# A change to a kernel

A Trainium2 kernel in Tile. Each change is traced through the code before it is run; then its result is given, and at the end why.

## The inputs

From the reference program:

~~~python
kernel_name = 'mk_conv_seq_d4_conv_nchw512_2cd87b'
~~~

The reference program's inputs, by name, type and shape:

~~~text
x: float32 [4, 512, 32, 32]
L0_conv_Wp: float32 [1536, 512]
L0_conv_bp: float32 [1536]
L0_conv_Wo: float32 [512, 512]
L0_conv_bo: float32 [512]
L1_conv_wq: float32 [64, 512]
L1_conv_bq: float32 [64]
L1_conv_wk: float32 [64, 512]
L1_conv_bk: float32 [64]
L1_conv_wv: float32 [512, 512]
L1_conv_bv: float32 [512]
L1_conv_gamma: float32 [1]
L2_conv_norm_w: float32 [512]
L2_conv_w_qkv: float32 [1536, 512]
L2_conv_b_qkv: float32 [1536]
L2_conv_w_proj: float32 [512, 512]
L2_conv_b_proj: float32 [512]
L3_conv_norm_w: float32 [512]
L3_conv_norm_b: float32 [512]
L3_conv_qkv_w: float32 [1536, 512]
L3_conv_qkv_b: float32 [1536]
L3_conv_proj_w: float32 [512, 512]
L3_conv_proj_b: float32 [512]
~~~

## The kernel

This version passes the check below. Parts that the changes do not touch are left out, as marked.

~~~python
import itertools
from contextlib import ExitStack, nullcontext
import numpy as np
import concourse.bacc as bacc
import concourse.bass as bass
import concourse.tile as tile
from concourse import mybir
from concourse._compat import with_exitstack
from concourse.bass_utils import run_bass_kernel_spmd
from concourse.masks import make_identity
F32 = mybir.dt.float32
AF = mybir.ActivationFunctionType
ALU = mybir.AluOpType
AX = mybir.AxisListType
P = 128
B = 4
C = 512
S = 1024
NC = C // P
NT = S // P
TB = 512
NTB = S // TB
QT = TB // P
M = 64
GROUP = 16
LIMIT = 1e18
COLS = [
# ... lines 28 to 37 left out
COL = {}
for _name, _n in COLS:
    COL[_name] = sum(n for _, n in COLS[: len(COL)])
NCOLS = sum(n for _, n in COLS)
@with_exitstack
def general_path(ctx: ExitStack, tc: tile.TileContext, d: dict, out: bass.AP):
    nc = tc.nc
    const = ctx.enter_context(tc.tile_pool(name="const", bufs=1))
    xpool = ctx.enter_context(tc.tile_pool(name="xpool", bufs=1))
    wpool = ctx.enter_context(tc.tile_pool(name="wpool", bufs=1))
    work = ctx.enter_context(tc.tile_pool(name="work", bufs=1))
    small = ctx.enter_context(tc.tile_pool(name="small", bufs=4))
    PSUM = bass.MemoryType.PSUM
    ps_acc = ctx.enter_context(tc.tile_pool(name="ps_acc", bufs=2, space=PSUM))
    ps_sc = ctx.enter_context(tc.tile_pool(name="ps_sc", bufs=2, space=PSUM))
    ps_tr = ctx.enter_context(tc.tile_pool(name="ps_tr", bufs=2, space=PSUM))
    def acc_tile():
        return ps_acc.tile([P, TB], F32, tag="acc", name="acc")
    def load_wqkv(src, split=False):
        t = wpool.tile([P, NC, 3 * C], F32, tag="wqkv", name="wqkv")
        v = src.rearrange("(c p) o -> p c o", p=P)
        if split:
            return t, v
        nc.sync.dma_start(t, v)
        return t
    def load_wo(src):
        t = wpool.tile([P, NC, C], F32, tag="wo", name="wo")
        nc.sync.dma_start(t, src.rearrange("(c p) o -> p c o", p=P))
        return t
    xs = [xpool.tile([P, NC, S], F32, tag=f"x{b}", name=f"x{b}") for b in range(B)]
    xin = d["x"].rearrange("b (c p) s -> b p c s", p=P)
    xout = out.rearrange("b (c p) s -> b p c s", p=P)
    cols = const.tile([P, NCOLS], F32, name="cols")
# ... lines 71 to 78 left out
    wqk1 = work.tile([P, NC, 2 * M], F32, tag="xn", bufs=2, name="wqk1")
    nc.sync.dma_start(wqk1, d["wqk1"].rearrange("(c p) o -> p c o", p=P))
    wv1 = work.tile([P, NC, C], F32, tag="xn", bufs=2, name="wv1")
    nc.sync.dma_start(wv1, d["wv1"].rearrange("(c p) o -> p c o", p=P))
    bq1 = const.tile([M, 1], F32, name="bq1")
    nc.sync.dma_start(bq1, d["bq1"])
    bk1 = const.tile([P, M], F32, name="bk1")
    nc.sync.dma_start(bk1, d["bk1"].partition_broadcast(P))
    gamma = const.tile([P, 1], F32, name="gamma")
    nc.sync.dma_start(gamma, d["gamma"].partition_broadcast(P))
    ident = const.tile([P, P], F32, name="ident")
    make_identity(nc, ident)
    ones = const.tile([P, P], F32, name="ones")
    nc.vector.memset(ones, 1.0)
    eps = const.tile([P, 1], F32, name="eps")
    nc.vector.memset(eps, 1e-5)
    gmat = const.tile([P, P // GROUP, GROUP], F32, name="gmat")
# ... lines 96 to 104 left out
    def col(name, c, p0=0, p1=P):
        return cols[p0:p1, COL[name] + c : COL[name] + c + 1]
    def project_qkv(wqkv, bias, scale, src):
        q = work.tile([P, NC, S], F32, tag="q", name="q")
        k = work.tile([P, NC, S], F32, tag="k", name="k")
        v = work.tile([P, NT, C], F32, tag="v", name="v")
        for tb in range(NTB):
# ... lines 112 to 139 left out
    def attention(b, q, k, v, heads, bias, wo, bo, hooks, last):
# ... lines 141 to 145 left out
        def head_rows(h):
            if hd >= P:
                return [h * nk + i for i in range(nk)], 0, P
            per = P // hd
            return [h // per], (h % per) * hd, (h % per + 1) * hd
        def scores(i):
            qb, h, t = items[i]
            chunks, p0, p1 = head_rows(h)
            ps = ps_sc.tile([P, S], F32, tag="sc", name="sc")
# ... lines 155 to 162 left out
            nmax = small.tile([P, 1], F32, tag="nmax", name="nmax")
            nc.vector.tensor_reduce(nmax, ps, AX.X, ALU.max, negate=True)
            pr = work.tile([P, S], F32, tag="pr", bufs=2, name="pr")
            rs = small.tile([P, 1], F32, tag="rs", name="rs")
            nc.scalar.activation(pr, ps, AF.Exp, bias=nmax, accum_out=rs)
            ri = small.tile([P, 1], F32, tag="ri", name="ri")
# ... lines 169 to 171 left out
        def transposes(i):
            qb, h, t = items[i]
            if t == 0:
                pts[qb, h] = [
                    work.tile([P, NT // 2, TB], F32, tag="pt", bufs=3, name="pt") for _ in range(2)
                ]
            pr = probs.pop(i)
            for half in range(2):
                ps = ps_tr.tile([P, NT // 2, P], F32, tag="tr", name="tr")
# ... lines 181 to 187 left out
        def values(qb, h):
            pt = pts.pop((qb, h))
            if h == 0:
                ots[qb] = work.tile([P, NC, TB], F32, tag="ot", name="ot")
# ... lines 192 to 220 left out
        while i < n + 2 or due:
# ... lines 222 to 234 left out
            i += 1
    def attention_layer(wqkv, wo, bias, bo, heads, norm=None, after_qkv=None, last=False):
        scale = float(C // heads) ** -0.5
        steps = NTB * heads * QT
        ready = {}
        def normed(b, tb):
            ready[b, tb] = norm(b, tb)
# ... lines 242 to 260 left out
    bv1 = work.tile([P, C], F32, tag="pr", bufs=2, name="bv1")
    nc.sync.dma_start(bv1, d["bv1"].partition_broadcast(P))
    def softplus(z, e, u, l):
        nc.vector.scalar_tensor_tensor(e, z, -1.0, z, ALU.mult, ALU.min)
        nc.scalar.activation(e, e, AF.Exp)
        nc.vector.tensor_scalar(u, e, 1.0, None, ALU.add)
        nc.scalar.activation(l, u, AF.Ln)
        nc.vector.scalar_tensor_tensor(u, u, 1.0, e, ALU.subtract, ALU.subtract)
        nc.vector.tensor_tensor(l, l, u, ALU.subtract)
        nc.vector.scalar_tensor_tensor(z, z, 0.0, l, ALU.max, ALU.add)
    def linear_attention(b):
        x = xs[b]
        qbuf = work.tile([P, NC, S], F32, tag="q", name="qbuf")
        qf = qbuf[:M, 0, :]
        for tb in range(NTB):
# ... lines 276 to 283 left out
        kbuf = work.tile([P, 4, NT, M], F32, tag="k", name="kbuf")
        kf = kbuf[:, 0]
        ps = acc_tile()
# ... lines 287 to 295 left out
        v = work.tile([P, NT, C], F32, tag="v", name="v1")
# ... lines 297 to 304 left out
        gate = small.tile([P, NC], F32, tag="gate", name="gate")
        gsum = small.tile([P, NC], F32, tag="gsum", name="gsum")
# ... lines 307 to 310 left out
        kv = work.tile([M, C], F32, tag="pt", bufs=3, name="kv")
        ps = acc_tile()
# ... lines 313 to 317 left out
        ksum = small.tile([M, M], F32, tag="ksum", bufs=2, name="ksum")
        ps = acc_tile()
# ... lines 320 to 324 left out
        for tb in range(NTB):
# ... lines 326 to 328 left out
            rd = work.tile([M, TB], F32, tag="pt", bufs=3, name="rd")
# ... lines 330 to 340 left out
    def layer_norm(b, tb):
        x = xs[b][:, :, bass.ts(tb, TB)]
        xn = work.tile([P, NC, TB], F32, tag="xn", bufs=2, name="ln")
        mean = acc_tile()
        for c in range(NC):
            nc.tensor.matmul(mean, lhsT=ones, rhs=x[:, c, :], start=(c == 0), stop=(c == NC - 1))
        for c in range(NC):
            nc.vector.scalar_tensor_tensor(
                xn[:, c, :], mean, -1.0 / C, x[:, c, :], ALU.mult, ALU.add
            )
        var = acc_tile()
        for c in range(NC):
            sq = work.tile([P, TB], F32, tag="sq", bufs=2, name="sq")
            nc.scalar.activation(sq, xn[:, c, :], AF.Square)
            nc.tensor.matmul(var, lhsT=ones, rhs=sq, start=(c == 0), stop=(c == NC - 1))
        rstd = work.tile([P, TB], F32, tag="sq", bufs=2, name="rstd")
        nc.scalar.activation(rstd, var, AF.Sqrt, bias=eps, scale=1.0 / C)
        nc.vector.reciprocal(rstd, rstd)
        for c in range(NC):
            nc.vector.scalar_tensor_tensor(
                xn[:, c, :], xn[:, c, :], col("nw2", c), rstd, ALU.mult, ALU.mult
            )
        return xn
# ... lines 364 to 369 left out
    def group_norm(b, tb):
        x = xs[b]
        if tb == 0:
            stats = small.tile([P, NC, NTB, nc.vector.BN_STATS_DIM], F32, tag="st", bufs=1, name="st")
            mv = small.tile([P, NC, 2], F32, tag="mv", bufs=1, name="mv")
# ... lines 375 to 383 left out
            gs = small.tile([P, NC, 2], F32, tag="gs", bufs=1, name="gs")
            nc.vector.tensor_copy(gs.rearrange("p c s -> p (c s)"), ps[:, : 2 * NC])
            gm, gv = gs[:, :, 0], gs[:, :, 1]
            dm = small.tile([P, NC], F32, tag="dm", bufs=1, name="dm")
# ... lines 388 to 391 left out
            a = small.tile([P, NC], F32, tag="ga", bufs=2, name="ga")
            sh = small.tile([P, NC], F32, tag="gb", bufs=2, name="gb")
            nc.vector.tensor_tensor(a, ps[:, :NC], gv, ALU.add)
            nc.scalar.activation(a, a, AF.Sqrt, bias=eps)
            nc.vector.reciprocal(a, a)
            nc.vector.tensor_tensor(a, a, cols[:, COL["nw3"] : COL["nw3"] + NC], ALU.mult)
            nc.vector.tensor_tensor(sh, gm, a, ALU.mult)
# ... lines 399 to 401 left out
        xn = work.tile([P, NC, TB], F32, tag="xn", bufs=2, name="gn")
# ... lines 403 to 411 left out
def plain_path(ctx: ExitStack, tc: tile.TileContext, d: dict, out: bass.AP, count):
    nc = tc.nc
    const = ctx.enter_context(tc.tile_pool(name="const", bufs=1))
    xpool = ctx.enter_context(tc.tile_pool(name="xpool", bufs=1))
    wpool = ctx.enter_context(tc.tile_pool(name="wpool", bufs=1))
    work = ctx.enter_context(tc.tile_pool(name="work", bufs=1))
    small = ctx.enter_context(tc.tile_pool(name="small", bufs=2))
    PSUM = bass.MemoryType.PSUM
    dram = ctx.enter_context(tc.tile_pool(name="dram", bufs=1, space=bass.MemoryType.DRAM))
    ps_acc = ctx.enter_context(tc.tile_pool(name="ps_acc", bufs=4, space=PSUM))
    ps_sc = ctx.enter_context(tc.tile_pool(name="ps_sc", bufs=2, space=PSUM))
    def acc_tile():
        return ps_acc.tile([P, TB], F32, tag="acc", name="acc")
    def two_tile(name):
        return ps_sc.tile([P, 2, TB], F32, tag="sc", name=name)
    def row_tile(name):
        return work.tile([P, TB], F32, tag="row", bufs=3, name=name)
    def pt_tile(name):
        return work.tile([P, 2, TB], F32, tag="pt", bufs=4, name=name)
    def sum_tile(name):
        return work.tile([P, 2, TB], F32, tag="sum", bufs=2, name=name)
    def many_tile(name):
        return work.tile([P, NC, TB], F32, tag="many", name=name)
    def v_tiles():
        return [work.tile([P, 2, C], F32, tag=f"v{i}", name=f"v{i}") for i in range(NT // 2)]
    def q_tiles():
        return [chunks_tile(f"q{tb}", f"q{tb}") for tb in range(NTB)]
    def chunks_tile(tag, name, bufs=1):
        return work.tile([P, NC, TB], F32, tag=tag, bufs=bufs, name=name)
    def load_wqkv(src):
        t = wpool.tile([P, NC, 3 * C], F32, tag="wqkv", name="wqkv")
        nc.sync.dma_start(t, src.rearrange("(c p) o -> p c o", p=P))
        return t
    def load_wo(src):
        t = wpool.tile([P, NC, C], F32, tag="wo", name="wo")
        nc.sync.dma_start(t, src.rearrange("(c p) o -> p c o", p=P))
        return t
    def load_bias(bv, wo, tiles, row=None):
        w = wo.rearrange("(c p) i -> p c i", p=P)
        if row is None:
            row = row_tile("bv")
        nc.sync.dma_start(row, bv.partition_broadcast(P))
        for i, t in enumerate(tiles):
            nc.sync.dma_start(t, w[:, 2 * i : 2 * i + 2, :])
        return row, tiles
    def weighted_bias(name, loaded):
        row, tiles = loaded
        bo = small.tile([P, NC], F32, tag=name, bufs=1, name=name)
        for c in range(NC):
            w = tiles[c // 2][:, c % 2, :]
            nc.vector.scalar_tensor_tensor(
                w, w, 1.0, row, ALU.mult, ALU.mult, accum_out=bo[:, c : c + 1]
            )
        if name in COL:
            nc.vector.tensor_tensor(bo, bo, cols[:, COL[name] : COL[name] + NC], ALU.add)
        return bo
    xs, homes = {}, {}
    def x_tile(b):
        xs[b] = xpool.tile([P, NC, S], F32, tag="x", bufs=2, name=f"x{b}")
        return xs[b]
    def away(b):
        homes[b] = dram.tile([P, NC, S], F32, tag=f"home{b}", bufs=1, name=f"home{b}")
        nc.sync.dma_start(homes[b], xs.pop(b))
    def back(b):
        nc.sync.dma_start(x_tile(b), homes.pop(b))
    xin = d["x"].rearrange("b (c p) s -> b p c s", p=P)
    xout = out.rearrange("b (c p) s -> b p c s", p=P)
    wqkv0 = wpool.tile([P, NC, 3 * C], F32, tag="wqkv", name="wqkv")
# ... lines 480 to 484 left out
    cols = const.tile([P, NCOLS], F32, name="cols")
# ... lines 486 to 494 left out
    block1 = chunks_tile("xn", "block1", 2)
    wqk1 = block1[:, 0, :].rearrange("p (c o) -> p c o", c=NC)
    nc.sync.dma_start(wqk1, d["wqk1"].rearrange("(c p) o -> p c o", p=P))
    feat = block1[:, 1:3, :].rearrange("p a s -> p (a s)")
    kv = block1[:, 3, :]
    bv1 = const.tile([P, C], F32, name="bv1")
    nc.sync.dma_start(bv1, d["bv1"].partition_broadcast(P))
    bqk1 = const.tile([P, 1], F32, name="bqk1")
    nc.sync.dma_start(bqk1, d["bqk1"])
    gamma = const.tile([P, 1], F32, name="gamma")
    nc.sync.dma_start(gamma, d["gamma"].partition_broadcast(P))
    ident = const.tile([P, P], F32, name="ident")
    make_identity(nc, ident)
    ones = const.tile([P, P], F32, name="ones")
    nc.vector.memset(ones, 1.0)
    eps = const.tile([P, 1], F32, name="eps")
    nc.vector.memset(eps, 1e-5)
    UNITS = B * NTB * (NC + 1 + NC)
    tops = const.tile([P, 2, UNITS], F32, name="tops")
    nc.vector.memset(tops, 0.0)
    unit = itertools.count()
    gmat = const.tile([P, P // GROUP, GROUP], F32, name="gmat")
    nc.vector.memset(gmat, 1.0 / GROUP)
# ... lines 518 to 525 left out
    def col(name, c, p0=0, p1=P):
        return cols[p0:p1, COL[name] + c : COL[name] + c + 1]
    def product(ps, lhs, rhs):
        for c in range(NC):
            nc.tensor.matmul(ps, lhsT=lhs(c), rhs=rhs(c), start=(c == 0), stop=(c == NC - 1))
# ... lines 531 to 533 left out
    def tick():
        for item in later:
            item[0] -= 1
        while later and later[0][0] <= 0:
            later.pop(0)[1]()
    def slot():
        tick()
        if pieces:
            pieces.pop(0)()
    idle = lambda: None
    soon = lambda: tc.high_priority(offset=300)
    def both(*fs):
        return lambda: [f() for f in fs]
    def flush():
        while later:
            later.pop(0)[1]()
        while pieces:
            pieces.pop(0)()
    def invert(rd, ps):
        nc.vector.reciprocal(rd, ps)
        n, m = next(unit), rd.shape[0]
        for i, t in enumerate((ps, rd)):
            closing[:] = [nc.vector.tensor_reduce(tops[:m, i, n : n + 1], t, AX.X, ALU.max).ins]
    def sum_inputs(tiles, inputs):
        t = tiles
        nc.vector.tensor_tensor(t[0], inputs(0, 1), inputs(0, 0), ALU.subtract)
        nc.vector.tensor_tensor(t[1], inputs(1, 1), t[0], ALU.subtract)
        nc.vector.tensor_tensor(t[2], inputs(1, 1), inputs(0, 1), ALU.subtract)
        last = nc.vector.tensor_tensor(t[3], inputs(1, 0), t[1], ALU.subtract)
        summed[:] = [last.ins]
        return t
    def sum_weights(s, w):
        nc.gpsimd.tensor_tensor(s[0], w(1, 0), w(1, 1), ALU.add)
        nc.gpsimd.tensor_tensor(s[1], s[0], w(0, 0), ALU.subtract)
        nc.gpsimd.tensor_tensor(s[2], w(0, 0), w(1, 0), ALU.subtract)
        nc.gpsimd.tensor_tensor(s[3], w(0, 1), s[1], ALU.subtract)
        return s
    def block_sums(w):
        s = sum_tile("ws").rearrange("p a (c m) -> p (a c) m", m=P)
        return sum_weights([s[:, 2 * i : 2 * i + 2, :] for i in range(4)], w)
    def tokens_moving(ps, w, x, m, o, start, stop):
        nc.tensor.matmul(
            ps, lhsT=w[:, m, :], rhs=x[:, m, :], start=start, stop=stop, skip_group_check=True
        )
    def seven_products(
        n, weights, inputs, bias, dst, sums, ws=None, matmul=tokens_moving, view=lambda ps: ps,
        slots=0, first=False, done=lambda tb, o: None,
    ):
        stt = nc.vector.scalar_tensor_tensor
        one, five, seven, made = {}, {}, {}, {}
        inner = lambda o: block_sums(lambda i, j: weights(i, j, o))
        def mult(o, ps, w, x, start=True, stop=True, ms=(0, 1)):
            for m in ms:
                matmul(ps, w, x, m, o, start and m == 0, stop and m == 1)
        def join(out, ps, i, o, other):
            with soon():
                if bias is None:
                    nc.vector.tensor_tensor(out, view(ps), other, ALU.add)
                else:
                    joined[:] = [stt(out, view(ps), bias(i, o), other, ALU.add, ALU.add).ins]
        def p1(o, ms=(0, 1)):
            if 0 in ms:
                one[o] = acc_tile()
            mult(o, one[o], weights(0, 0, o), inputs(0, 0), stop=False, ms=ms)
            if 1 in ms:
                nc.scalar.copy(dst(0, 1, o), view(one[o]))
        def p2(o, ms=(0, 1)):
            mult(o, one[o], weights(0, 1, o), inputs(1, 0), start=False, ms=ms)
            if 1 in ms and bias is None:
                nc.scalar.copy(dst(0, 0, o), view(one.pop(o)))
            elif 1 in ms:
                nc.scalar.activation(dst(0, 0, o), one.pop(o), AF.Identity, bias=bias(0, o))
        def p3(o):
            mult(o, five[o], made[o][3], inputs(1, 1), start=False)
            join(dst(0, 1, o), five.pop(o), 0, o, dst(0, 1, o))
            done(1, o)
        def p4(o):
            mult(o, seven[o], weights(1, 1, o), t[3], start=False)
            join(dst(1, 0, o), seven.pop(o), 1, o, dst(0, 1, o))
            done(0, o)
        def p5(o):
            five[o] = acc_tile()
            mult(o, five[o], made[o][0], t[0], stop=False)
            join(dst(1, 1, o), five[o], 1, o, dst(1, 1, o))
        def p6(o):
            ps = acc_tile()
            mult(o, ps, made[o][1], t[1])
            with soon():
                nc.vector.tensor_tensor(dst(0, 1, o), dst(0, 1, o), view(ps), ALU.add)
        def p7(o):
            seven[o] = acc_tile()
            mult(o, seven[o], made[o][2], t[2], stop=False)
            with soon():
                nc.vector.tensor_tensor(dst(1, 1, o), dst(0, 1, o), view(seven[o]), ALU.add)
# ... lines 628 to 667 left out
    def weights_moving(ps, w, x, m, o, start, stop):
        for r in range(2):
            nc.tensor.matmul(
                ps[:, bass.ts(r, C // 2)], lhsT=x[:, m, bass.ts(2 * o + r, P)], rhs=w[:, m, :],
                start=(start and r == 0), stop=stop, skip_group_check=True,
            )
    def keys_first(ps, w, x, m, o, start, stop):
        nc.tensor.matmul(
            ps, lhsT=x[:, m, bass.ts(o, P)], rhs=w[:, m, :], start=start, stop=stop,
            skip_group_check=True,
        )
# ... lines 679 to 694 left out
    def project_qkv(wqkv, bias, src, vt, room, first=False, between=lambda: None):
        q = q_tiles()
        k = work.tile([P, NC, S], F32, tag="k", name="k")
        inputs = lambda j, tb: src(tb)[:, 2 * j : 2 * j + 2, :]
        made = []
        def sums():
            with tc.issue_after(closing.pop()) if closing else nullcontext():
                made.extend(sum_inputs([pt_tile("t") for _ in range(4)], inputs))
            return made
# ... lines 704 to 718 left out
    def output_sums(wo):
        t = work.tile([P, 4, NC // 2, C // 2], F32, tag="os", bufs=1, name="os")
        return sum_weights(
            [t[:, i] for i in range(4)],
            lambda i, j: wo[:, 2 * j : 2 * j + 2, i * C // 2 : (i + 1) * C // 2],
        )
    def attention(b, q, key, v, heads, scale, wo, os, bo, hooks={}, last=False, end=None, plain=False):
# ... lines 726 to 733 left out
        half = lambda i: slice(i * P // 2, (i + 1) * P // 2)
# ... lines 735 to 771 left out
                        parts_of[qb] = many_tile("sums")
# ... lines 773 to 820 left out
            rds[qb, g] = row_tile("rd")
            invert(rds[qb, g], ps)
        def sum_shared(us):
# ... lines 824 to 833 left out
            rd = row_tile("rd")
            invert(rd[:m], ps[:m])
            spread = work.tile([P, NC, TB], F32, tag="rds", name="rds")
            home = dram.tile(
# ... lines 838 to 849 left out
        def normalise_shared(us):
            with tc.issue_after(summed[0] if us[-1] == steps[-1][:2] else adds[-1]):
                for u in us:
                    normalise(*u)
        def normalise(qb, g):
            rd = rds.pop((qb, g))
            o = ots[qb][:, g, :]
            source = outs.pop((qb, g))[0] if (qb, g) in outs else o
            nc.vector.tensor_tensor(o, source, rd, ALU.mult)
            xv = x[:, g, bass.ts(qb, TB)]
            with tc.issue_after(exps[-1]):
                nc.scalar.activation(xv, xv, AF.Identity, bias=bo[:, g : g + 1])
        def finish(qb, o, ps):
            xv = x[:, o, bass.ts(qb, TB)]
            nc.vector.tensor_tensor(xv, ps, xv, ALU.add)
            if last:
                nc.sync.dma_start(xout[b, :, o, bass.ts(qb, TB)], xv)
        def project_out(qb):
# ... lines 868 to 873 left out
            two = work.tile([P, 2, TB], F32, tag="ou", bufs=1, name="ou")
            d, e = (view(two[:, i, :]) for i in range(2))
            t = work.tile([P, 3, 2, n], F32, tag="oi", bufs=1, name="oi")
            t = [t[:, i] for i in range(3)] + [inputs(0, 1)]
            ps = {}
            def mult(i, w, t, start=True, stop=True):
                if start:
                    ps[i] = acc_tile()
                for m, o in itertools.product(range(2), range(2)):
                    nc.tensor.matmul(
                        ps[i][:, bass.ts(o, n)], lhsT=w[:, m, bass.ts(o, P)], rhs=t[:, m, :],
                        start=(start and m + o == 0), stop=(stop and m == 1), skip_group_check=True,
                    )
            def add(i, out, *others):
                for a in (view(ps[i]), *others):
                    nc.vector.tensor_tensor(out, out, a, ALU.add)
            def finish(i, tb, *args):
                add(*args)
                if last:
                    nc.sync.dma_start(
                        xout[b, :, 2 * i : 2 * i + 2, qb * TB + tb * n : qb * TB + (tb + 1) * n],
                        xv(i, tb),
                    )
# ... lines 897 to 899 left out
            def second():
                mult(1, w(0, 1), inputs(1, 0), start=False)
                finish(0, 0, 1, xv(0, 0))
                mult(6, os[1], t[1])
                add(6, d)
            def third():
                mult(7, os[2], t[2], stop=False)
                nc.vector.tensor_tensor(e, d, view(ps[7]), ALU.add)
                mult(5, os[0], t[0], stop=False)
                finish(1, 1, 5, xv(1, 1), e)
            def fourth():
                mult(7, w(1, 1), t[3], start=False)
                finish(1, 0, 7, xv(1, 0), d)
                mult(5, os[3], inputs(1, 1), start=False)
                finish(0, 1, 5, xv(0, 1), d)
            return second, third, fourth
        def project_out_plain(qb):
            ot = ots.pop(qb)
            for a in range(0, NC, 2):
                two = {o: acc_tile() for o in (a, a + 1)}
                for cs in (range(NC - 1), (NC - 1,)):
                    for o, c in itertools.product(two, cs):
                        nc.tensor.matmul(
                            two[o], lhsT=wo[:, c, bass.ts(o, P)], rhs=ot[:, c, :],
                            start=(c == 0), stop=(c == NC - 1),
                        )
                for o, ps in two.items():
                    finish(qb, o, ps)
# ... lines 928 to 944 left out
        per = 2 if pair else 1
        parts = []
        for m in range(0, len(steps) + 2, per):
# ... lines 948 to 950 left out
            for n in range(m, m + per):
                if n >= 2:
# ... lines 953 to 972 left out
                    elif final and not pair and not us:
                        normalise(qb, g)
                    if n - 2 == len(steps) - 1 and end is not None:
                        flush()
                        end_program(qb)
# ... lines 978 to 996 left out
    def one_head(b, q, ws, acc, xn, sums, v, scale, bias, room, between, parts):
        x = xs[b]
        wide = wpool.tile([P, NC, C], F32, tag="wo", name="pts")
# ... lines 1000 to 1004 left out
        def exp(tb, o):
            pt = pts[tb * NC + o]
            nc.scalar.activation(pt, pt, AF.Exp, scale=scale)
            taken.append(pt)
            if len(taken) > 1:
                nc.vector.tensor_tensor(acc, acc if len(taken) > 2 else taken[0], pt, ALU.add)
        seven_products(
            NC,
            lambda i, j, o: q[i][:, 2 * j : 2 * j + 2, :],
            lambda j, tb: xn[tb][:, 2 * j : 2 * j + 2, :],
            None,
            lambda i, tb, o: pts[tb * NC + o][:, i, :],
            lambda: sums,
# ... lines 1018 to 1021 left out
        def row_sums():
            rows = two_tile("rowsum")
            for t in range(NTB):
                nc.tensor.matmul(
                    rows[:, t, :], lhsT=ones, rhs=acc[:, t, :], start=True, stop=True
                )
            return rows
        def add_block(m, tb, t, source, quotient):
            nc.vector.tensor_tensor(t, source, quotient, ALU.mult)
            xv = x[:, m, bass.ts(tb, TB)]
            nc.vector.scalar_tensor_tensor(xv, t, bias[:, m : m + 1], xv, ALU.add, ALU.add)
        flush()
        between()
        if parts:
            rds = chunks_tile("q0", "rd")
            for k, (qb, m) in enumerate(itertools.product(range(NTB), range(NC))):
                if parts:
                    parts.pop(0)()
                out = acc_tile()
                for i, j in enumerate(order):
                    nc.tensor.matmul(
                        out, lhsT=v[j // 2][:, j % 2, bass.ts(m, P)], rhs=pts[j][:, qb, :],
                        start=(i == 0), stop=(i == NT - 1),
                    )
                if k == 0:
# ... lines 1047 to 1056 left out
        ws = [quarter(t) for t in (xn[1][:, 2:4, :], room[1][:, :2, :], room[1][:, 2:4, :])]
        ts = [chunks_tile("q0", "ts"), room[0], None, chunks_tile("q1", "ts")]
        weights = lambda i, j: [v[2 * j + m // 2][:, m % 2, i * n : (i + 1) * n] for m in range(4)]
        inputs = lambda j, tb: [pts[4 * j + m][:, tb, :] for m in range(4)]
# ... lines 1061 to 1065 left out
        ps = {}
        def each(out, a, b, op):
            for args in zip(out, a, b):
                nc.vector.tensor_tensor(*args, op)
        def mult(i, o, w, t, start=True, stop=True):
            if start:
                ps[i, o] = acc_tile()
            for m in range(4):
                nc.tensor.matmul(
                    ps[i, o], lhsT=w[m][:, bass.ts(o, P)], rhs=t[m],
                    start=(start and m == 0), stop=(stop and m == 3), skip_group_check=True,
                )
        def finish(i, tb, o, t, source):
            add_block(2 * i + o, tb, t, source, quotients[tb])
        def add(out, a, b):
            with soon():
                nc.vector.tensor_tensor(out, a, b, ALU.add)
        def p1(o):
            mult(1, o, weights(0, 0), inputs(0, 0), stop=False)
            nc.scalar.copy(d[o], ps[1, o])
        def p2(o):
            mult(1, o, weights(0, 1), inputs(1, 0), start=False)
        def p3(o):
            mult(5, o, s4, inputs(1, 1), start=False)
            add(d[o], d[o], ps[5, o])
            finish(0, 1, o, d[o], d[o])
        def p4(o):
            mult(7, o, weights(1, 1), t4, start=False)
            add(e[o], d[o], ps[7, o])
            finish(1, 0, o, e[o], e[o])
        def p5(o):
            mult(5, o, s1, t1, stop=False)
            add(e[o], e[o], ps[5, o])
            finish(1, 1, o, e[o], e[o])
        def p6(o):
            mult(6, o, s2, t2)
            add(d[o], d[o], ps[6, o])
        def p7(o):
            mult(7, o, s3, t3, stop=False)
            add(e[o], d[o], ps[7, o])
        p1(0)
        p1(1)
        each(s1, weights(1, 0), weights(1, 1), ALU.add)
        each(s2, s1, weights(0, 0), ALU.subtract)
        each(t1, inputs(0, 1), inputs(0, 0), ALU.subtract)
        each(t2, inputs(1, 1), t1, ALU.subtract)
        p2(0)
        p2(1)
# ... lines 1114 to 1116 left out
        for o in range(2):
            finish(0, 0, o, e[o], ps[1, o])
        each(s3, weights(0, 0), weights(1, 0), ALU.subtract)
        each(t3, inputs(1, 1), inputs(0, 1), ALU.subtract)
        each(t4, inputs(1, 0), t2, ALU.subtract)
        each(s4, weights(0, 1), s2, ALU.subtract)
        for f, o in [
            (p6, 0), (p7, 0), (p6, 1), (p5, 0), (p4, 0), (p7, 1), (p3, 0), (p5, 1), (p4, 1), (p3, 1)
        ]:
            f(o)
    def softplus(z, e, u, l):
        nc.vector.scalar_tensor_tensor(e, z, -1.0, z, ALU.mult, ALU.min)
        nc.scalar.activation(e, e, AF.Exp)
        nc.vector.tensor_scalar(u, e, 1.0, None, ALU.add)
        nc.scalar.activation(l, u, AF.Ln)
        nc.vector.scalar_tensor_tensor(u, u, 1.0, e, ALU.subtract, ALU.subtract)
        nc.vector.tensor_tensor(l, l, u, ALU.subtract)
        nc.vector.scalar_tensor_tensor(z, z, 0.0, l, ALU.max, ALU.add)
    def linear_attention(b, scratch):
        x = xs[b]
        t = {}
        flat = lambda tile: tile.rearrange("p a s -> p (a s)")
        def features(tb):
            if tb == 0:
                t["ps"] = two_tile("feat")
            product(
                t["ps"][:, tb, :], lambda c: wqk1[:, c, :], lambda c: x[:, c, bass.ts(tb, TB)]
            )
            if tb == NTB - 1:
                nc.scalar.activation(feat, flat(t.pop("ps")), AF.Identity, bias=bqk1)
                softplus(feat, *(flat(scratch(i)) for i in range(3)))
        def gates():
            gate = t["gate"] = small.tile([P, NC], F32, tag="gate", name="gate")
            gsum = small.tile([P, NC], F32, tag="gsum", name="gsum")
            nc.vector.tensor_reduce(gate, x, AX.X, ALU.max)
            for c in range(NC):
                copy = flat(scratch(3))
                nc.scalar.activation(copy, x[:, c, :], AF.Identity, accum_out=gsum[:, c : c + 1])
            nc.vector.scalar_tensor_tensor(gate, gsum, 1.0 / S, gate, ALU.mult, ALU.add)
            nc.vector.tensor_scalar(gate, gate, gamma, None, ALU.mult)
        def transpose_x(i):
            ps = two_tile("xt")
            for s in range(2):
                for c in range(NC):
                    nc.tensor.transpose(
                        ps[:, s, bass.ts(c, P)], x[:, c, bass.ts(2 * i + s, P)], ident
                    )
            t["xt", i] = scratch((i + 3) % 4)
            if i % 2:
                nc.vector.tensor_copy(t["xt", i], ps)
            else:
                nc.scalar.copy(t["xt", i], ps)
        def transpose_keys():
            ps = two_tile("keys")[:, 0, :]
            for j in range(NT):
                nc.tensor.transpose(ps[:, bass.ts(j, M)], feat[M:, bass.ts(j, P)], ident[M:, M:])
            kf = row_tile("kf")
            nc.scalar.copy(kf, ps)
            t["kf"] = kf.rearrange("p (t m) -> p t m", m=M)
            part = t["part"] = small.tile([P, 2, M], F32, tag="kpart", bufs=1, name="kpart")
            nc.vector.tensor_reduce(
                part[:, 0, :], kf.rearrange("p (t m) -> p m t", m=M), AX.X, ALU.add
            )
            nc.vector.tensor_copy(part[:, 1, :], part[:, 0, :])
        def keys_times_x(i):
            if i == 0:
                t["kx"] = acc_tile()
            xt = t.pop(("xt", i))
            for s in range(2):
                nc.tensor.matmul(
                    t["kx"][s * M : (s + 1) * M, :], lhsT=t["kf"][:, 2 * i + s, :],
                    rhs=xt[:, s, :], start=(i == 0), stop=(i == NT // 2 - 1),
                )
            if i == NT // 2 - 1:
                kx = row_tile("kx")
                nc.scalar.copy(kx, t["kx"])
                t["kx"] = kx
        def sum_keys():
            ps = two_tile("ksum")[:, 0, :M]
            nc.tensor.matmul(
                ps, lhsT=t["part"].rearrange("p a m -> p (a m)"), rhs=ones[:, :M],
                start=True, stop=True,
            )
            t["ksum"] = small.tile([M, M], F32, tag="ksum", name="ksum")
            nc.vector.tensor_scalar(t["ksum"], ps[:M], 1e-6, None, ALU.add)
            t["kcol"] = small.tile([P, 1], F32, tag="kcol", name="kcol")
            nc.vector.tensor_copy(t["kcol"], ps[:, :1])
        def divide_queries():
            ps = two_tile("denom")
            for tb in range(NTB):
                nc.tensor.matmul(
                    ps[:M, tb, :], lhsT=t["ksum"], rhs=feat[:M, bass.ts(tb, TB)],
                    start=True, stop=True,
                )
            t["denom"] = ps
            divide(0)
        def divide(tb):
            qv = feat[:M, bass.ts(tb, TB)]
            rd = row_tile("rdq")[:M, :]
            nc.vector.reciprocal(rd, t["denom"][:M, tb, :])
            nc.vector.tensor_tensor(qv, qv, rd, ALU.mult)
            if tb == NTB - 1:
                nc.sync.dma_start(feat[M:, :], feat[:M, :])
        def transpose_kx():
            ps = two_tile("kxt")[:, 0, :]
            for c in range(NC):
                nc.tensor.transpose(ps[:, bass.ts(c, P)], t["kx"][:, bass.ts(c, P)], ident)
            halves = row_tile("kxh")
            nc.scalar.copy(halves, ps)
            h = halves.rearrange("p (c a m) -> p c a m", c=NC, m=M)
            kxt = t["kxt"] = row_tile("kxt").rearrange("p (c a m) -> p c a m", c=NC, m=M)
            for a in range(2):
                nc.vector.tensor_tensor(
                    kxt[:, :, a, :], h[:, :, 0, :], h[:, :, 1, :], ALU.add
                )
        def keys_times_values():
            ps = two_tile("kv")[:, 0, :]
            product(
                ps, lambda c: t["kxt"][:, c].rearrange("p a m -> p (a m)"), lambda c: wv1[:, c, :]
            )
            nc.vector.scalar_tensor_tensor(kv, bv1, t["kcol"], ps, ALU.mult, ALU.add)
        def update(tb):
            ps = [two_tile("upd") for _ in range(NC // 2)]
            for o in range(NC):
                h = slice(o % 2 * M, (o % 2 + 1) * M)
                nc.tensor.matmul(
                    ps[o // 2][:, o % 2, :], lhsT=kv[h, bass.ts(o, P)],
                    rhs=feat[h, bass.ts(tb, TB)], start=True, stop=True,
                )
            for o in range(NC):
                xv = x[:, o, bass.ts(tb, TB)]
                nc.vector.scalar_tensor_tensor(
                    xv, ps[o // 2][:, o % 2, :], t["gate"][:, o : o + 1], xv, ALU.mult, ALU.add
                )
        return [
            gates,
# ... lines 1253 to 1260 left out
            both(lambda: keys_times_x(2), lambda: keys_times_x(3), sum_keys),
            divide_queries,
            transpose_kx,
            lambda: divide(1),
            keys_times_values,
            idle,
            *[lambda tb=tb: update(tb) for tb in range(NTB)],
        ]
    def layer_norm(b, tb, tiles):
        x = lambda c: xs[b][:, c, bass.ts(tb, TB)]
        t = {}
        def add():
            s = t["s"] = row_tile("s")
            nc.vector.tensor_tensor(s, x(0), x(1), ALU.add)
            for c in range(2, NC):
                nc.vector.tensor_tensor(s, s, x(c), ALU.add)
        def center():
            xn = tiles[tb]
            t["ps"] = two_tile("lnsums")
            mean = t["ps"][:, 0, :]
            nc.tensor.matmul(mean, lhsT=ones, rhs=t["s"], start=True, stop=True)
            for c in range(NC):
                nc.vector.scalar_tensor_tensor(
                    xn[:, c, :], mean, -1.0 / C, x(c), ALU.mult, ALU.add
                )
            for c in range(NC):
                sq = row_tile("sq")
                nc.scalar.activation(sq, xn[:, c, :], AF.Square)
                if c == 0:
                    t["sq"] = sq
                else:
                    nc.vector.tensor_tensor(t["sq"], t["sq"], sq, ALU.add)
        def spread():
            xn = tiles[tb]
            var = t["ps"][:, 1, :]
            nc.tensor.matmul(var, lhsT=ones, rhs=t["sq"], start=True, stop=True)
            rstd = t["rstd"] = row_tile("rstd")
            nc.scalar.activation(rstd, var, AF.Sqrt, bias=eps, scale=1.0 / C)
            nc.vector.reciprocal(rstd, rstd)
        def scale():
            xn, rstd = tiles[tb], t["rstd"]
            for c in range(NC):
                nc.vector.scalar_tensor_tensor(
                    xn[:, c, :], xn[:, c, :], col("nw2", c), rstd, ALU.mult, ALU.mult
                )
        return [add, center, spread, scale]
    affine = {}
    def group_norm(b, tb, xn):
        x = xs[b]
        if tb == 0:
            stats = small.tile([P, NC, NTB, nc.vector.BN_STATS_DIM], F32, tag="st", bufs=1, name="st")
            mv = small.tile([P, NC, 2], F32, tag="mv", bufs=1, name="mv")
# ... lines 1313 to 1318 left out
        def means():
            ps = two_tile("gmean")[:, 0, : 2 * NC]
            nc.tensor.matmul(
                ps, lhsT=g, rhs=mv.rearrange("p c s -> p (c s)"), start=True, stop=True
            )
            gs = t["gs"] = small.tile([P, NC, 2], F32, tag="gs", bufs=1, name="gs")
            nc.vector.tensor_copy(gs.rearrange("p c s -> p (c s)"), ps)
            dm = t["dm"] = small.tile([P, NC], F32, tag="dm", bufs=1, name="dm")
            nc.vector.tensor_tensor(dm, mv[:, :, 0], gs[:, :, 0], ALU.subtract)
            nc.vector.tensor_tensor(dm, dm, dm, ALU.mult)
        def variances():
            gm, gv = t["gs"][:, :, 0], t["gs"][:, :, 1]
            ps = two_tile("gvar")[:, 0, :NC]
            nc.tensor.matmul(ps, lhsT=g, rhs=t["dm"], start=True, stop=True)
            a = small.tile([P, NC], F32, tag="ga", name="ga")
            sh = small.tile([P, NC], F32, tag="gb", name="gb")
            nc.vector.tensor_tensor(a, ps, gv, ALU.add)
            nc.scalar.activation(a, a, AF.Sqrt, bias=eps)
            nc.vector.reciprocal(a, a)
            nc.vector.tensor_tensor(a, a, cols[:, COL["nw3"] : COL["nw3"] + NC], ALU.mult)
            nc.vector.tensor_tensor(sh, gm, a, ALU.mult)
            nc.vector.tensor_tensor(sh, cols[:, COL["nb3"] : COL["nb3"] + NC], sh, ALU.subtract)
            affine[b] = a, sh
        def scale():
            a, sh = affine[b]
            for c in range(NC):
                nc.vector.tensor_scalar(
                    xn[:, c, :], x[:, c, bass.ts(tb, TB)], a[:, c : c + 1], sh[:, c : c + 1],
                    ALU.mult, ALU.add,
                )
        return [means, idle, variances, idle, scale] if tb == 0 else [scale]
    def verdict():
        assert next(unit) <= UNITS
        ok = const.tile([P, 2 * UNITS], F32, name="ok")
        nc.vector.tensor_scalar(ok, tops.rearrange("p a n -> p (a n)"), LIMIT, None, ALU.is_le)
        row = const.tile([P, 1], F32, name="row")
        nc.vector.tensor_reduce(row, ok, AX.X, ALU.min)
        ps = acc_tile()
        nc.tensor.matmul(ps[:1, :1], lhsT=row, rhs=ones[:, :1], start=True, stop=True)
        nc.vector.tensor_copy(count, ps[:1, :1])
    with tc.manual_schedule(engines={mybir.EngineType.PE}):
        bo0 = []
        def outputs_bias():
            if not bo0:
                with tc.issue_after(joined.pop()):
                    bo0.append(weighted_bias("bo0", loaded0))
        for b in range(B):
# ... lines 1366 to 1382 left out
            if b == B - 1:
                w2 = wpool.tile([P, 3 * NC, C], F32, tag="wqkv", name="w2")
# ... lines 1385 to 1389 left out
        def normed_tiles(b):
            if b % 2 == 0:
                t = work.tile([P, NTB, NC, TB], F32, tag="k", name="ln")
                return [t[:, tb, :, :] for tb in range(NTB)]
            return [chunks_tile("xn", "ln", 2) for _ in range(NTB)]
        def fold(ps, left, right, o):
            product(ps, lambda c: w2[:, left + c, bass.ts(o, P)], lambda c: right[:, c, :])
        wk = w2[:, NC : 2 * NC, :]
        two = two_tile("g")
        gps = {o: two[:, o, :] for o in range(2)}
        for o in gps:
# ... lines 1401 to 1418 left out
        for o in range(NC):
            ps = gps.get(o)
            if ps is None:
                ps = acc_tile()
                fold(ps, 0, wk, o)
            nc.scalar.copy(gq[:, o, :], ps)
            if o not in gps:
                slot()
        hv = w2[:, :NC, :]
        for o in range(NC):
            ps = acc_tile()
            fold(ps, 2 * NC, wo2, o)
            nc.scalar.copy(hv[:, o, :], ps)
            slot()
        with tc.issue_after(closing.pop()):
# ... lines 1434 to 1438 left out
        for b in range(B):
# ... lines 1440 to 1442 left out
            def sums():
                if b == 0:
                    made.extend(sum_inputs(spare, normed(xn)))
                return made
# ... lines 1447 to 1457 left out
            halves = work.tile([P, 2, 2, TB], F32, tag="os", name="qs")
            third = work.tile([P, 2, TB], F32, tag="oi", name="qs")
# ... lines 1460 to 1485 left out
            project_v(vt, hv, normed(xn), made, wpool.tile([P, NC, C], F32, tag="wo", name="ws"))
            one_head(
                b, q, places, work.tile([P, 2, TB], F32, tag="ou", name="acc"), xn, made, vt,
# ... lines 1489 to 1499 left out
        def group_normed(b, tb, ready):
            ready[tb] = chunks_tile("xn", "gn", 2)
            return group_norm(b, tb, ready[tb])
# ... lines 1503 to 1505 left out
        for b in range(B):
            vt = v_tiles()
            q, k = project_qkv(
                wqkv3, "bqkv3", lambda tb: ready[tb], vt,
                lambda: wpool.tile([P, NC, C], F32, tag="wo", name="ws") if b == 0
# ... lines 1511 to 1531 left out
def conv_seq(ctx: ExitStack, tc: tile.TileContext, d: dict, out: bass.AP):
    nc = tc.nc
    flag = ctx.enter_context(tc.tile_pool(name="flag", bufs=1))
    count = flag.tile([1, 1], mybir.dt.int32, name="count")
    plain_path(tc, d, out, count)
    good = nc.values_load(count, min_val=0, max_val=P)
    with tc.If(good < P):
        general_path(tc, d, out)
def kernel(**inputs):
# ... lines 1541 to 1582 left out
    d = {
        n: nc.dram_tensor(f"in_{n}", a.shape, mybir.dt.from_np(a.dtype), kind="ExternalInput").ap()
        for n, a in arrays.items()
    }
    out = nc.dram_tensor("out_0", (B, C, S), F32, kind="ExternalOutput").ap()
# ... lines 1588 to 1592 left out
~~~

## The check

Each version is built for the chip and then run in the instruction-level simulator with its race detector on. The run must end, and the outputs must be finite and agree with the reference within bounds. A version can fail by a data race, a semaphore race, a deadlock, NaN or inf, wrong values, a read of memory that it has not written, or a refusal by the build. The simulator fills memory that was never written with NaN and refuses most reads of bytes that still belong to an earlier tile. Tile gives a tile its slot at its first write; tiles of one tag take their slots in the order in which the code first writes them, while other ready work may be reordered; a deadlock over slots is found when the kernel is built.

## Change 1, to the kernel above

~~~diff
--- before.py
+++ after.py
@@ -499,8 +499,12 @@
     kv = block1[:, 3, :]
     bv1 = const.tile([P, C], F32, name="bv1")
     nc.sync.dma_start(bv1, d["bv1"].partition_broadcast(P))
-    bqk1 = const.tile([P, 1], F32, name="bqk1")
-    nc.sync.dma_start(bqk1, d["bqk1"])
+    bqk1 = const.tile([P, NTB], F32, name="bqk1")
+    nc.sync.dma_start(bqk1[:, 0:1], d["bqk1"])
+    for h in range(2):
+        nc.sync.dma_start(
+            bqk1[h * M : (h + 1) * M, 1:2], d["bqk1"][(1 - h) * M : (2 - h) * M]
+        )
     gamma = const.tile([P, 1], F32, name="gamma")
     nc.sync.dma_start(gamma, d["gamma"].partition_broadcast(P))
     ident = const.tile([P, P], F32, name="ident")
@@ -1136,15 +1140,23 @@
         x = xs[b]
         t = {}
         flat = lambda tile: tile.rearrange("p a s -> p (a s)")
+        half = lambda h: slice(h * M, (h + 1) * M)
         def features(tb):
             if tb == 0:
                 t["ps"] = two_tile("feat")
-            product(
-                t["ps"][:, tb, :], lambda c: wqk1[:, c, :], lambda c: x[:, c, bass.ts(tb, TB)]
-            )
-            if tb == NTB - 1:
-                nc.scalar.activation(feat, flat(t.pop("ps")), AF.Identity, bias=bqk1)
-                softplus(feat, *(flat(scratch(i)) for i in range(3)))
+                product(t["ps"][:, 0, :], lambda c: wqk1[:, c, :], lambda c: x[:, c, :TB])
+                return
+            ps = t.pop("ps")
+            for c, h in itertools.product(range(NC), range(2)):
+                nc.tensor.matmul(
+                    ps[half(h), 1, :], lhsT=wqk1[:, c, half(1 - h)], rhs=x[:, c, TB:],
+                    start=(c == 0), stop=(c == NC - 1),
+                )
+            for i in range(NTB):
+                nc.scalar.activation(
+                    feat[:, bass.ts(i, TB)], ps[:, i, :], AF.Identity, bias=bqk1[:, i : i + 1]
+                )
+            softplus(feat, *(flat(scratch(i)) for i in range(3)))
         def gates():
             gate = t["gate"] = small.tile([P, NC], F32, tag="gate", name="gate")
             gsum = small.tile([P, NC], F32, tag="gsum", name="gsum")
@@ -1167,11 +1179,15 @@
             else:
                 nc.scalar.copy(t["xt", i], ps)
         def transpose_keys():
-            ps = two_tile("keys")[:, 0, :]
+            ps = two_tile("keys")
+            each = NT // NTB
             for j in range(NT):
-                nc.tensor.transpose(ps[:, bass.ts(j, M)], feat[M:, bass.ts(j, P)], ident[M:, M:])
+                h = half(1 - j // each)
+                nc.tensor.transpose(
+                    ps[:, j // each, bass.ts(j % each, M)], feat[h, bass.ts(j, P)], ident[h, h]
+                )
             kf = row_tile("kf")
-            nc.scalar.copy(kf, ps)
+            nc.scalar.copy(kf.rearrange("p (b f) -> p b f", b=NTB), ps[:, :, : each * M])
             t["kf"] = kf.rearrange("p (t m) -> p t m", m=M)
             part = t["part"] = small.tile([P, 2, M], F32, tag="kpart", bufs=1, name="kpart")
             nc.vector.tensor_reduce(
@@ -1197,26 +1213,22 @@
                 ps, lhsT=t["part"].rearrange("p a m -> p (a m)"), rhs=ones[:, :M],
                 start=True, stop=True,
             )
-            t["ksum"] = small.tile([M, M], F32, tag="ksum", name="ksum")
-            nc.vector.tensor_scalar(t["ksum"], ps[:M], 1e-6, None, ALU.add)
+            t["ksum"] = small.tile([P, M], F32, tag="ksum", name="ksum")
+            nc.vector.tensor_scalar(t["ksum"], ps, 1e-6, None, ALU.add)
             t["kcol"] = small.tile([P, 1], F32, tag="kcol", name="kcol")
             nc.vector.tensor_copy(t["kcol"], ps[:, :1])
         def divide_queries():
-            ps = two_tile("denom")
+            ps = two_tile("denom")[:, 0, :]
             for tb in range(NTB):
                 nc.tensor.matmul(
-                    ps[:M, tb, :], lhsT=t["ksum"], rhs=feat[:M, bass.ts(tb, TB)],
-                    start=True, stop=True,
-                )
-            t["denom"] = ps
-            divide(0)
-        def divide(tb):
-            qv = feat[:M, bass.ts(tb, TB)]
-            rd = row_tile("rdq")[:M, :]
-            nc.vector.reciprocal(rd, t["denom"][:M, tb, :])
-            nc.vector.tensor_tensor(qv, qv, rd, ALU.mult)
-            if tb == NTB - 1:
-                nc.sync.dma_start(feat[M:, :], feat[:M, :])
+                    ps[half(tb), :], lhsT=t["ksum"][half(tb)],
+                    rhs=feat[half(tb), bass.ts(tb, TB)], start=True, stop=True,
+                )
+            rd = row_tile("rdq")
+            nc.vector.reciprocal(rd, ps)
+            for tb in range(NTB):
+                qv = feat[half(tb), bass.ts(tb, TB)]
+                nc.vector.tensor_tensor(qv, qv, rd[half(tb)], ALU.mult)
         def transpose_kx():
             ps = two_tile("kxt")[:, 0, :]
             for c in range(NC):
@@ -1235,18 +1247,17 @@
                 ps, lambda c: t["kxt"][:, c].rearrange("p a m -> p (a m)"), lambda c: wv1[:, c, :]
             )
             nc.vector.scalar_tensor_tensor(kv, bv1, t["kcol"], ps, ALU.mult, ALU.add)
-        def update(tb):
-            ps = [two_tile("upd") for _ in range(NC // 2)]
-            for o in range(NC):
-                h = slice(o % 2 * M, (o % 2 + 1) * M)
-                nc.tensor.matmul(
-                    ps[o // 2][:, o % 2, :], lhsT=kv[h, bass.ts(o, P)],
-                    rhs=feat[h, bass.ts(tb, TB)], start=True, stop=True,
-                )
-            for o in range(NC):
-                xv = x[:, o, bass.ts(tb, TB)]
+        def update(a):
+            for o in (2 * a, 2 * a + 1):
+                ps = two_tile("upd")
+                for tb in range(NTB):
+                    nc.tensor.matmul(
+                        ps[:, tb, :], lhsT=kv[half(tb), bass.ts(o, P)],
+                        rhs=feat[half(tb), bass.ts(tb, TB)], start=True, stop=True,
+                    )
+                xv = x[:, o, :]
                 nc.vector.scalar_tensor_tensor(
-                    xv, ps[o // 2][:, o % 2, :], t["gate"][:, o : o + 1], xv, ALU.mult, ALU.add
+                    xv, flat(ps), t["gate"][:, o : o + 1], xv, ALU.mult, ALU.add
                 )
         return [
             gates,
@@ -1261,10 +1272,9 @@
             both(lambda: keys_times_x(2), lambda: keys_times_x(3), sum_keys),
             divide_queries,
             transpose_kx,
-            lambda: divide(1),
             keys_times_values,
             idle,
-            *[lambda tb=tb: update(tb) for tb in range(NTB)],
+            *[lambda a=a: update(a) for a in range(NC // 2)],
         ]
     def layer_norm(b, tb, tiles):
         x = lambda c: xs[b][:, c, bass.ts(tb, TB)]
~~~

### Trace

1. The hunks, in order.
- `bqk1` grows from [128,1] to [128,2]; three DMAs: column 0 whole, column 1 in two swapped halves.
- `features`: block 0 as before into `ps[:, 0, :]`; block 1 becomes eight matmuls into partition halves of `ps[:, 1, :]`; two activations write `feat`.
- `transpose_keys`: both banks of `two_tile("keys")`; source half depends on `j`; the copy into `kf` is 3-D.
- `sum_keys`: `ksum` grows from [64,64] to [128,64].
- `divide_queries`: two matmuls into halves of `two_tile("denom")[:, 0, :]`; one `rdq` tile of tag "row"; `divide` and its DMA `feat[M:, :] <- feat[:M, :]` go.
- `update(a)`: one "sc" tile per `o`, one bank per `tb`.
- The step list loses `lambda: divide(1)`.

2. Layout. In the old code `feat[:M]` is read as queries and `feat[M:]` as keys, so columns 0:64 of `wqk1[:, c, :]` are query weights and 64:128 key weights. After the change block 0 (columns 0:512 of `feat`) keeps queries on partitions 0:64. For block 1, h=0 writes partitions 0:64 with `half(1)`, the keys; h=1 writes 64:128 with `half(0)`, the queries. So queries of block tb lie on `half(tb)` and keys on `half(1 - tb)`.

3. Bias. h=0: `bqk1[0:64, 1:2]` takes `d["bqk1"][64:128]`, key bias on the key half. h=1: `bqk1[64:128, 1:2]` takes rows 0:64, query bias on the query half. Both columns are written on all 128 partitions, by DMAs to disjoint bytes. The bias operand `bqk1[:, i : i + 1]` is a [128,1] fp32 pointer at a 4-byte offset, which is element-aligned.

4. Interleaved accumulation in `features`. Order: (c0,h0) start, (c0,h1) start, (c1,h0), ..., (c3,h1). Does the second start clear the first group's bits? The Trainium skill, PSUM — Partial Sum Buffer, states that a first matmul clears its bank only on the quadrants it writes, and that groups in different quadrants are independent. h=0 writes quadrants 0-1 and h=1 quadrants 2-3, so (c1,h0) finds its bits set and adds. Both use K=128 rows, so they are column tiles of one row tile, on disjoint partitions, which that page permits in one bank. Block 0 sits in the other bank ([P,2,512] fp32 is two banks). The sums are right. Both activations read banks whose matmuls wrote all 128 partitions.

5. `transpose_keys`. `each` = 8 // 2 = 4. j=0: h = half(1) = 64:128, tokens 0:128, output `ps[:, 0, 0:64]`. j=3: same half, `ps[:, 0, 192:256]`. j=4: h = half(0), tokens 512:640, `ps[:, 1, 0:64]`. j=7: `ps[:, 1, 192:256]`. Each reads the key half by step 2, with `ident[h, h]` on the same partitions. The two row tiles (row 64 and row 0) go to different banks, so the author kept them apart here. The copy reads `ps[:, :, :256]`, exactly the written columns, and flat position b·256 + (j%4)·64 equals j·64, the old order of `kf`.

6. `sum_keys`. `lhsT` is `part` as [128,128], with `part[:, 1, :]` a copy of `part[:, 0, :]`, so `ps` [128,64] is written on all partitions and rows 64:128 repeat rows 0:64. The old code already read `ps[:, :1]` whole. `ksum[half(1)]` therefore holds the same sums. Bytes per partition stay at 256.

7. `divide_queries`, the matmuls. `ps = two_tile("denom")[:, 0, :]` is one bank.
- tb=0: `lhsT=ksum[0:64]`, `rhs=feat[0:64, 0:512]`, output `ps[0:64, :]`: row tile 0, column tile 0.
- tb=1: `lhsT=ksum[64:128]`, `rhs=feat[64:128, 512:1024]`, output `ps[64:128, :]`: row tile 64, column tile 64.
The Trainium skill, TensorE: Matmul & The Clock Gate, states that the row position follows the start partition of the operands and that matmuls on distinct row groups run concurrently, starting nanoseconds apart. These two are neighbours on the TensorE queue, with K=64 each and the same bank. The old code ran both at row tile 0 and into separate banks, `ps[:M, tb, :]`.

8. Does anything order the two? They write disjoint partitions and read separate inputs, so no data dependency joins them, and Tile gives two TensorE instructions queue order only. The page on Tile calls that order enough except for two TensorE writes from different row tiles into one bank, where it advises giving each row tile a PSUM tile of its own. No instruction lies between them, and no `issue_after` or wait is printed.

9. Does the quadrant difference close it? The Trainium skill, PSUM — Partial Sum Buffer, quotes the vendor guide: column tiles may share a bank on disjoint partitions, while different row tiles may not access the same bank at once, and software must synchronise them. The collision it reports as measured is on one bank × quadrant; here the quadrants are 0-1 against 2-3, so the measured case does not cover this one. The quoted rule is per bank without a quadrant exception, and this pair breaks it as written. Whether the race detector judges per bank or per quadrant is not shown; that is the doubt in the finding. The pair is issued back to back for every b, whatever the schedule.

10. The rest of `divide_queries`. `reciprocal(rd, ps)` reads 128 written partitions. `qv` and `rd[half(tb)]` start on the same partition, 0 or 64, so both SBUF inputs share a quadrant. The key halves stay unscaled. Tag "row" sees one `rdq` where it saw two, which eases its three slots; the "denom" slot is released earlier than before.

11. The removed DMA. It duplicated the queries onto partitions 64:128, and its waits on the key transposes and on `divide` go with it. The only reader of the copy was the old `update`. The new one reads `feat[half(tb), ts(tb)]`, the divided queries. `kv` is valid on both halves, since `kxt[:, :, a, :]` is written with the same sum for a = 0, 1.

12. `update`. a=0 gives o = 0, 1; a=1 gives o = 2, 3. For each o, tb=0 (row 0) writes bank 0 and tb=1 (row 64) bank 1 of the tile. The next o starts at row 0 in the other of two "sc" slots, or after the reader's release. `flat(ps)` is [128,1024], token-ordered like `x[:, o, :]`, one PSUM input of VectorE across two banks; VectorE is allowed to read PSUM. Each tile is read and freed before a third is needed, so no slot cycle forms.

13. The step list is one entry shorter. Lines 1253 to 1260 and the caller that consumes the list are left out and are not guessed at.

14. Weighing. Layout, bias, accumulation bits, written regions and slots all close. One fault stands: two row tiles writing one PSUM bank in `divide_queries`, unordered, on every batch, while `transpose_keys` and `update` separate such pairs by bank. The values would be right if the disjoint quadrants were accepted, which leaves room for a pass. The forecast is a PSUM bank conflict reported as a data race.

Verdict before the run: it fails with a data race (chance of passing: 42 in 100).

### Result

The version passed the check. It also gave the right result on a Trainium2 chip.

## Why change 1 passed

A near version failed with a data race:

~~~text
PsumBankConflict: PSUM bank conflict (core 0): PE WRITE(keys_1505) and the earlier PE WRITE(keys_1505) both use PSUM bank 4, partitions 0-31, and nothing orders them: the earlier instruction is PE instruction #776 and engine PE is only synchronized with PE instructions through #758. PSUM collision: two Tensor Engine matmuls from different row tiles (stationary operands at SBUF partitions 64 and 0, tiling mode 64x128) write the same PSUM bank quadrant (partitions 0-127 and 0-127) without ordering. The PE array runs different row tiles of one tiling mode concurrently; on trn2 this is NRT error 1004 (PSUM_COLLISION) at 4 or more fp32 columns per matmul and silently wrong sums at 1-2 columns.
[cut]
~~~

From that version to this one:

~~~diff
--- before.py
+++ after.py
@@ -1180,10 +1180,13 @@
                 nc.scalar.copy(t["xt", i], ps)
         def transpose_keys():
-            ps = two_tile("keys")[:, 0, :]
+            ps = two_tile("keys")
+            each = NT // NTB
             for j in range(NT):
-                h = half(1 - j * NTB // NT)
-                nc.tensor.transpose(ps[:, bass.ts(j, M)], feat[h, bass.ts(j, P)], ident[h, h])
+                h = half(1 - j // each)
+                nc.tensor.transpose(
+                    ps[:, j // each, bass.ts(j % each, M)], feat[h, bass.ts(j, P)], ident[h, h]
+                )
             kf = row_tile("kf")
-            nc.scalar.copy(kf, ps)
+            nc.scalar.copy(kf.rearrange("p (b f) -> p b f", b=NTB), ps[:, :, : each * M])
             t["kf"] = kf.rearrange("p (t m) -> p t m", m=M)
             part = t["part"] = small.tile([P, 2, M], F32, tag="kpart", bufs=1, name="kpart")
~~~

The change puts the queries and keys of block 1 on swapped partition halves, so neighbouring TensorE instructions come from row tiles 0 and 64. The deciding rule is in the message: unordered matmuls from different row tiles of one tiling mode must not write the same PSUM bank quadrant.

`transpose_keys` was the most exposed place. Trips j=0 to 3 read `feat` at partition 64, trips j=4 to 7 at partition 0, and all write partitions 0-127. The near version sent all eight into `two_tile("keys")[:, 0, :]`, one bank. Its message names `keys_1505`, stationary operands at partitions 64 and 0, and outputs on 0-127; the pair likely straddles j=3 and j=4. The original kernel had that line too, but every transpose read `feat[M:, ...]`, one row tile. Here `ps[:, j // each, bass.ts(j % each, M)]` gives each row tile its own bank.

In `divide_queries` two row tiles share a bank, but `ps[half(tb), :]` puts them on quadrants 0-1 and 2-3.

The PSUM page cited in step 9 reports the measured row-tile collision per bank × quadrant, as the message does. The vendor sentence it quotes says per bank, which is stricter than the message. The chip run gave the right result; whether the two matmuls overlapped there is not shown.

The trace in hindsight. Step 14 went wrong, on ground that step 9 prepared. Step 9 found the closing fact, "here the quadrants are 0-1 against 2-3", then leaned on the per-bank vendor sentence: "this pair breaks it as written". That is true of the sentence, and step 9 left the detector's unit open; step 14 then counted the pair as a fault, which takes the whole bank as the unit of conflict. The page cited in step 9 defines a collision between two engines per bank × quadrant, states its guarding rule that way, and calls guarding by bank the simple version. The output slice `ps[half(tb), :]` showed the disjoint quadrants before the run.

Step 14 took support from "`transpose_keys` and `update` separate such pairs by bank". Those outputs, `ps[:, j // each, ...]` and `ps[:, tb, :]`, span all 128 partitions, so only a bank can part them. That does not carry over to 64-partition outputs.

Step 5 closed the real risk correctly. The indices in steps 2 to 7 and 12 recount as written.

To carry over. When a change makes neighbouring matmuls or transposes read operands from different start partitions, list the bank and the 32-partition quadrants of each output. Outputs from different row tiles of one tiling mode that share a quadrant need separate banks or an ordering; the pair here on disjoint quadrants of one bank passed the check and gave the right result on the chip.
